# A change to a kernel

A Trainium2 kernel in raw Bass. Each change is traced through the code before it is run; then its result is given, and at the end why.

## The inputs

From the reference program:

~~~python
kernel_name = 'mk_flamingo_gated_d2_seqx_r4_644b22'
~~~

The reference program's inputs, by name, type and shape:

~~~text
x: float32 [8, 256, 256]
ctx_1024: float32 [8, 77, 256]
g_xattn: float32 [2]
g_ffn: float32 [2]
L0_xattn_Wq: float32 [256, 256]
L0_xattn_Wkv: float32 [512, 256]
L0_xattn_Wout: float32 [256, 256]
L0_xattn_bout: float32 [256]
L0_ffn_w1: float32 [8, 256, 704]
L0_ffn_w3: float32 [8, 256, 704]
L0_ffn_w2: float32 [8, 704, 256]
L1_xattn_W_q: float32 [256, 256]
L1_xattn_b_q: float32 [256]
L1_xattn_W_k: float32 [256, 256]
L1_xattn_b_k: float32 [256]
L1_xattn_W_v: float32 [256, 256]
L1_xattn_b_v: float32 [256]
L1_xattn_W_o: float32 [256, 256]
L1_xattn_b_o: float32 [256]
L1_ffn_ln_g: float32 [256]
L1_ffn_ln_b: float32 [256]
L1_ffn_Wr: float32 [256, 7]
L1_ffn_W1: float32 [7, 256, 1024]
L1_ffn_W3: float32 [7, 256, 1024]
L1_ffn_W2: float32 [7, 1024, 256]
L1_ffn_W1s: float32 [256, 1024]
L1_ffn_W3s: float32 [256, 1024]
L1_ffn_W2s: float32 [1024, 256]
~~~

## The kernel

This version passes the check below. Parts that the changes do not touch are left out, as marked.

~~~python
from contextlib import ExitStack
import numpy as np
import concourse.bass as bass
from concourse import mybir
ALU = mybir.AluOpType
ACT = mybir.ActivationFunctionType
F32 = mybir.dt.float32
F32R = mybir.dt.float32r
I32 = mybir.dt.int32
AX_X = mybir.AxisListType.X
P = 128
B, S, D = 8, 256, 256
KT = D // P
HALVES = S // P
T = B * HALVES
KV, H, HD = 77, 16, 16
# ... lines 17 to 20 left out
E0, F0 = 8, 704
C0 = S // E0
M0 = 6
E1, F1, CAP = 7, 1024, 732
FT = F1 // P
# ... lines 26 to 29 left out
PIECE = 512
Q, K, V, O = range(4)
def flamingo_program(nc, x, ctx_t, attn_w, rows, cols, gates, router_w, w_first, w_second, xe, ye, v_d, out):
    with ExitStack() as scope:
        def sem(name):
            return scope.enter_context(nc.semaphore(name))
# ... lines 36 to 38 left out
        def sb(name, shape, dt=F32):
            size = int(np.prod(shape[1:])) * 4
            t = nc.alloc_sbuf_tensor_at(name, shape, dt, offset=place[0])
            place[0] += size + (-size) % 64
            return t
        xs = sb("residual", [P, T, D])
        act_hi = sb("act_hi", [P, KT, B * S], F32R)
        act_lo = sb("act_lo", [P, KT, B * S], F32R)
        raw = sb("raw", [P, 9, PIECE])
        w_hi = sb("w_hi", [P, 12, PIECE], F32R)
        w_lo = sb("w_lo", [P, 12, PIECE], F32R)
        yh = sb("yh", [P, B, HALVES * D])
        ident = sb("ident", [P, P])
        before = sb("before", [P, P])
        ones = sb("ones", [P, P])
        head_mask = sb("head_mask", [P, HT])
        neg_half = sb("neg_half", [P, HALVES])
        eps_tile = sb("eps", [P, HALVES])
        row = sb("row", [P, 5, D])
        bias_cols = sb("bias_cols", [P, 2, 2, KT])
        gate = sb("gate", [P, 4])
# ... lines 60 to 65 stand in the diff
        ctx_all = sb("ctx_all", [P, KT, B * KV])
        kb = sb("kb", [P, 2, KT, SC])
        v_rows = sb("v_rows", [P, 2, D])
        v_blk = sb("v_blk", [P, KT * PT, P])
        prob = [sb(f"prob{u}", [P, PT * P]) for u in range(4)]
        prob_t = sb("prob_t", [P, KT * PT, S])
        first_hidden_end = phase + 3 * PIECE * 4 + (FT + M0) * CAP * 4
# ... lines 73 to 77 left out
        silu = sb("silu", [P, 2, PIECE])
        prod = sb("prod", [P, PIECE])
# ... lines 80 to 82 left out
        xn2 = sb("xn2", [P, HALVES, D])
# ... lines 84 to 93 left out
        stats2 = sb("stats2", [P, HALVES, 6])
        mv2 = sb("mv2", [P, HALVES, 2])
        rstd2 = sb("rstd2", [P, HALVES])
        stats3 = sb("stats3", [P, HALVES, 6])
        mv3 = sb("mv3", [P, HALVES, 2])
        rstd3 = sb("rstd3", [P, HALVES])
        q_t = sb("q_t", [P, KT, S])
# ... lines 101 to 103 left out
        xe_hi = sb("xe_hi", [P, KT, CAP], F32R)
        xe_lo = sb("xe_lo", [P, KT, CAP], F32R)
        eq = sb("eq", [P, T, E1])
# ... lines 107 to 114 stand in the diff
        den = sb("den", [P, T])
        gates12 = sb("gates12", [P, 2, T])
        pos = sb("pos", [P, 2 * T])
        first = sb("first", [P, 2 * T])
        keep = sb("keep", [P, 2 * T])
        slot = sb("slot", [P, 2 * T])
        slot_put = sb("slot_put", [P, 2 * T], I32)
        slot_get = sb("slot_get", [P, 2 * T], I32)
        weight = sb("weight", [P, 2 * T])
        end_ffn = place[0]
        yh_rows = yh[:].rearrange("p b n -> p (b n)")
# ... lines 126 to 134 left out
        bank = [psum(f"bank{i}", [P, 512]) for i in range(2)]
        score = [psum(f"score{i}", [P, 1024]) for i in range(2)]
        bank_p = [psum(f"bank_p{i}", [P, 512]) for i in range(2)]
        banks = [bank[0][:], bank[1][:], score[0][:, 0:512], score[0][:, 512:], score[1][:, 0:512], score[1][:, 512:],
                 bank_p[0][:], bank_p[1][:]]
        x_first, x_rest, small_in, zero_out = sem("x_first"), sem("x_rest"), sem("small_in"), sem("zero_out")
        wk_in, wa_in, ctx_in, ctx_all_in = sem("wk_in"), sem("wa_in"), sem("ctx_in"), sem("ctx_all_in")
        v_out, v_pad = sem("v_out"), sem("v_pad")
        v_in = [sem(f"v_in{i}") for i in range(KT)]
        raw_in = [sem(f"raw_in{i}") for i in range(9)]
        consts, masked, zeros, v_zero, tanh_done = sem("consts"), sem("masked"), sem("zeros"), sem("v_zero"), sem("tanh_done")
        bias_done = sem("bias_done")
        stats_done, mv_done, eps_done, rstd_done, xn_ready, xnt_psum, xnt_ready = (
            sem(n) for n in ("stats_done", "mv_done", "eps_done", "rstd_done", "xn_ready", "xnt_psum", "xnt_ready"))
        stats2_done, mv2_done, eps2_done, rstd2_done, xn2_ready, xn2t_psum, stage_ready, hi_ready, lo_ready = (
            sem(n) for n in ("stats2_done", "mv2_done", "eps2_done", "rstd2_done", "xn2_ready", "xn2t_psum",
# ... lines 151 to 157 stand in the diff
            sem(n) for n in ("s_psum", "max_done", "sub_done", "exp_done", "sum_done", "recip_done", "norm_done"))
        pt_psum, pt_ready, v_psum, v_ready, pv_psum, ot_ready, o_psum, x_new = (
            sem(n) for n in ("pt_psum", "pt_ready", "v_psum", "v_ready", "pv_psum", "ot_ready", "o_psum", "x_new"))
        x_ffn, xb_done = sem("x_ffn"), sem("xb_done")
        hi13, lo13, hi2, lo2, lo2_first = sem("hi13"), sem("lo13"), sem("hi2"), sem("lo2"), sem("lo2_first")
        gu_psum, silu_done, gu_free, hid_hi_done, hid_ready, tail_zero = (
            sem(n) for n in ("gu_psum", "silu_done", "gu_free", "hid_hi_done", "hid_ready", "tail_zero"))
        y0_psum, y0_done = sem("y0_psum"), sem("y0_done")
# ... lines 166 to 172 stand in the diff
        PIECES0 = M0 * E0
        SHARED_CHUNKS = B * S // PIECE
        EARLY = SHARED_CHUNKS // 2
        GU_SHARED = M0 * E0
        GU_ROUTED = GU_SHARED + FT * EARLY
        GU_LATE = GU_ROUTED + 2 * FT * E1
        STREAM = E1 + 2
        assert SLOTS * D % (P * B) == 0 and SLOTS * D // P // B <= B * HALVES * D
# ... lines 181 to 184 left out
        def piece13_slot_load(x1, f):
            return E0 + (2 * x1 if f < 4 else x1) + 1
        def piece2_slot_load(x1, j):
            return E0 + 2 * x1 + 2
        def settle(eng):
            eng.wait_ge(consts, 1)
# ... lines 191 to 194 left out
        def _(sp):
            def matrix(layer, w):
                return sp.dma_start(wa[:, :, w, :], attn_w[layer, :, :, w, :].rearrange("k p n -> p k n"))
            def place_values(b, g):
                sp.wait_ge(v_ready, g + 1)
                v_g = v_d[bass.ds(g, 1), :, :].rearrange("a k n -> (a k) n")
                sp.dma_start(v_g[0:KV, :], v_rows[0:KV, bass.ds(b % 2, 1), :].rearrange("p a d -> p (a d)")).then_inc(v_out, 16)
# ... lines 202 to 213 left out
            def zero_slots(b):
                sp.dma_start(zero_at[:, bass.ds(b * zero_w, zero_w)], yh_rows[:, 0:zero_w]).then_inc(zero_out, 16)
# ... lines 216 to 243 left out
            sp.dma_start(xs[:, 0:HALVES, :], x[:, 0:HALVES, :]).then_inc(x_first, 16)
# ... lines 245 to 251 left out
            sp.dma_start(row[:], rows).then_inc(small_in, 16)
            sp.dma_start(rw[:], router_w).then_inc(small_in, 16)
            sp.dma_start(xs[:, HALVES:, :], x[:, HALVES:, :]).then_inc(x_rest, 16)
# ... lines 255 to 273 left out
            for m in range(M0):
                sp.wait_ge(lo13, M0 * (E0 - 1) + m + 1)
                sp.dma_start(raw[:, m, :], w_second[0, m]).then_inc(raw_in[m], 16)
            sp.wait_ge(x_new, B)
            for w in (Q, V, O):
                matrix(1, w).then_inc(wa_in, 16)
            sp.wait_ge(lo2, E0)
            sp.wait_ge(lo2_first, 2 * E0)
# ... lines 282 to 290 left out
            def pieces13(x1):
                for f in range(FT):
                    if f < 4:
                        sp.wait_ge(lo2, E0 + 4 * (x1 - 1) + f + 1)
# ... lines 295 to 306 left out
            sp.wait_ge(scattered, 16 * 2 * T)
# ... lines 308 to 327 left out
        def _(pe):
# ... lines 329 to 344 left out
            def norm_t(g):
                pe.wait_ge(xn_ready, g + 1)
                transpose4(bank[0], xn).then_inc(xnt_psum, 1)
            def norm2_t(g):
                pe.wait_ge(xn2_ready, g + 1)
                transpose4(bank[0], xn2).then_inc(xn2t_psum, 1)
# ... lines 351 to 400 left out
            def attention_step(layer, b, n):
                g = b + B * layer
                start = layer == 0 and n == 0
                settled = n is None or n >= 2
# ... lines 405 to 423 left out
                if n != B - 1:
                    if not settled:
                        pe.wait_ge(v_ready, g + 1)
                    else:
                        pe.wait_ge(stage_ready, g - 1)
                        if layer == 1:
                            pe.wait_ge(logit_done, b - 1)
# ... lines 431 to 434 left out
                if n != B - 1:
                    if n != 0:
                        pe.wait_ge(x_new, g)
                    queries(g + 1)
                    values(g + 1)
            def attention(layer):
# ... lines 441 to 452 left out
                pe.wait_ge(x_new, g)
# ... lines 454 to 456 left out
                if layer == 1:
                    pe.wait_ge(logit_done, B - 2)
# ... lines 459 to 461 left out
                    route_logits(g - 1, B - 2)
                weighted_values(g, 1)
# ... lines 464 to 474 stand in the diff
                    pe.wait_ge(hi13, M0 * e + m + 1)
                    pe.wait_ge(lo13, M0 * e + m + 1)
                    pe.wait_ge(gu_free, M0 * e + m + 1)
                    for gu in range(2 if m < M0 - 1 else 1):
                        for kt in range(KT):
                            c = kt * (2 * P if m < M0 - 1 else P) + gu * P
                            rhs = [a[:, kt, :].rearrange("p (b s) -> p b s", s=S)[:, :, bass.ds(e * C0, C0)] for a in (act_hi, act_lo)]
                            last = mm3(banks[2 + m % 3][:, gu * S:(gu + 1) * S], w_hi[:, m, c:c + P], w_lo[:, m, c:c + P],
# ... lines 483 to 515 left out
            def shared_gate_up(c, f):
                n = shared_base(c) + f
                pe.wait_ge(gu_free, n + 2)
                gate_up(n, f, PIECE, *([a[:, kt, c * PIECE:(c + 1) * PIECE] for kt in range(KT)] for a in (act_hi, act_lo)))
# ... lines 520 to 523 left out
            def shared_weights(entry):
                pe.wait_ge(hi13, PIECES0 + FT * (entry + 1))
                pe.wait_ge(lo13, PIECES0 + FT * (entry + 1))
            def shared_down_weights(entry):
                pe.wait_ge(hi2, 3 * E0 + 4 * (entry + 1))
                pe.wait_ge(lo2, E0 + 4 * (entry + 1))
            def shared(c):
                for f in range(FT):
                    shared_gate_up(c, f)
                shared_down_weights(0 if c < EARLY else STREAM - 1)
                for j in range(4):
                    shared_down(c, j)
# ... lines 536 to 545 left out
            def expert(e, last_one):
# ... lines 547 to 559 left out
                pe.wait_ge(hi2, 3 * E0 + 4 * (e + 1) + 4)
                pe.wait_ge(lo2, E0 + 4 * (e + 1) + 4)
# ... lines 562 to 567 left out
            attention(0)
            pe.wait_ge(lo_ready, B)
            pe.wait_ge(hi_ready, B)
# ... lines 571 to 592 stand in the diff
            pe.wait_ge(ys_done, 4 * EARLY)
            expert(0, False)
            with pe.Fori(1, E1 - 1) as e:
                expert(e, False)
            expert(E1 - 1, True)
            shared_weights(STREAM - 1)
            pe.wait_ge(yr_copied, TT * E1)
            shared(2)
            shared(3)
        @block.scalar
        def _(act):
            def split13(slot_f, n_load, at, width=PIECE):
                act.wait_ge(raw_in[slot_f], 16 * n_load)
                nc.scalar.activation(w_hi[:, at, 0:width], raw[:, slot_f, 0:width], ACT.Copy).then_inc(hi13, 1)
            def split2(slot_j, n_load, at):
                act.wait_ge(raw_in[slot_j], 16 * n_load)
                nc.scalar.activation(w_hi[:, at, :], raw[:, slot_j, :], ACT.Copy).then_inc(hi2, 1)
# ... lines 610 to 616 left out
            def norm_t(g):
                act.wait_ge(xnt_psum, g + 1)
                nc.scalar.activation(xn_t[:].rearrange("p k s -> p (k s)"), bank[0][:], ACT.Copy).then_inc(xnt_ready, 1)
            def norm2_t(g, first):
                act.wait_ge(xn2t_psum, g + 1)
                if not first:
                    act.wait_ge(lo_ready, g)
                    act.wait_ge(hi_ready, g)
                nc.scalar.activation(stage[:].rearrange("p k s -> p (k s)"), bank[0][:], ACT.Copy).then_inc(stage_ready, 1)
            def high(g, b):
                act.wait_ge(stage_ready, g + 1)
                nc.scalar.activation(act_hi[:, :, bass.ds(b * S, S)], stage[:], ACT.Copy).then_inc(hi_ready, 1)
# ... lines 629 to 634 left out
            def exps(g, u):
                act.wait_ge(sub_done, 4 * g + u + 1)
                pv = prob[u][:, 0:SC]
                nc.scalar.activation(pv, pv, ACT.Exp).then_inc(exp_done, 1)
            def probs_t(g, u):
                dt, qt = divmod(u, 2)
                for grp, (j, n) in enumerate(((0, 3), (3, 2))):
                    act.wait_ge(pt_psum, 8 * g + 2 * u + grp + 1)
                    at = dt * PT + j
                    nc.scalar.activation(prob_t[:, at:at + n, qt * P:(qt + 1) * P],
                                         bank_p[grp][:, 0:n * P].rearrange("p (j n) -> p j n", j=n), ACT.Copy).then_inc(pt_ready, 1)
            def out_t(g):
                act.wait_ge(pv_psum, KT * g + KT)
                nc.scalar.activation(o_t[:].rearrange("p k s -> p (k s)"), bank[1][:], ACT.Copy).then_inc(ot_ready, 1)
            def attention_step(layer, b, n):
                g = b + B * layer
                settled = n is None or n >= 2
                exps(g, 0)
# ... lines 653 to 658 stand in the diff
                if settled:
                    high(g - 2, b - 2)
                exps(g, 2)
# ... lines 662 to 666 left out
                if layer == 0 and settled:
                    p = bass.ds(b - 2, 1)
                    nc.scalar.activation(w_hi[:, p, :], raw[:, p, :], ACT.Copy).then_inc(hi13, 1)
                if n != B - 1:
                    norm_t(g + 1)
                exps(g, 3)
# ... lines 673 to 678 stand in the diff
                norm_t(B * layer)
                queries(layer, B * layer)
                if layer == 1:
                    act.wait_ge(y0_psum, E0)
# ... lines 683 to 687 left out
                    attention_step(layer, 2, 2)
                with act.Fori(3 if layer == 0 else 2, B - 1) as b:
                    attention_step(layer, b, None)
# ... lines 691 to 696 stand in the diff
                out_t(g)
# ... lines 698 to 703 stand in the diff
                act.wait_ge(gu_psum, n + 1)
                act.wait_ge(gu_free, n + 2)
                nc.scalar.activation(silu[0:rows_n, buf, 0:width], src, ACT.Silu).then_inc(silu_done, 1)
            def first_layer(e, i, part):
                for m in range(M0):
                    src = banks[2 + m % 3]
                    silu_of(M0 * e + m, m % 2, src[:, 0:S] if m < M0 - 1 else src[0:64, 0:S], P if m < M0 - 1 else 64, S)
                    if m < 3:
                        split2(M0 + m, e + 1, M0 + m)
                    split13(m, e + 2, m)
                act.wait_ge(y0_psum, e + 1)
                for h in range(HALVES):
                    for j in range(B // HALVES):
# ... lines 717 to 729 stand in the diff
                        split2(f, piece2_slot_load(STREAM - 1, f), FT + f)
            def expert(e, last_one):
                for hf in range(2):
                    for f in range(FT):
                        silu_of(GU_ROUTED + 2 * FT * e + FT * hf + f, f % 2, banks[2 + 2 * (f % 2)][:, 0:HC], P, HC)
                        if hf == 0 and f < 4:
                            split2(f, piece2_slot_load(e + 1, f), FT + f)
# ... lines 737 to 742 left out
            def slots_hi(e, hf):
                for kt in range(KT):
                    act.wait_ge(xet_psum, 4 * e + KT * hf + kt + 1)
                    nc.scalar.activation(xe_hi[:, kt, hf * HC:(hf + 1) * HC], bank[kt][:, 0:HC], ACT.Copy).then_inc(xe_hi_done, 1)
# ... lines 747 to 749 left out
            act.wait_ge(zero_out, 16 * B)
            per = E0 // HALVES
            with act.Fori(0, HALVES) as part:
# ... lines 753 to 761 stand in the diff
            with act.Fori(0, E1 - 1) as e:
                expert(e, False)
            expert(E1 - 1, True)
            shared(2)
            shared(3)
        @block.vector
        def _(dve):
# ... lines 769 to 771 left out
            def row_stats(src, st, st_sem, m, m_sem, g):
                for h in range(HALVES):
# ... lines 774 to 792 left out
            def normalise(src, dst, m, r, r_sem, done, g):
                dve.wait_ge(r_sem, g + 1)
                for h in range(HALVES):
                    last = nc.vector.tensor_scalar(dst[:, h, :], src(h), m[:, h, 0:1], r[:, h:h + 1], ALU.subtract, ALU.mult)
                last.then_inc(done, 1)
            def norm(layer, b, first):
# ... lines 799 to 801 left out
                normalise(lambda h: xs_row(b, h), xn, mv, rstd, rstd_done, xn_ready, g)
            def norm2(layer, b, g, first):
                if not first:
                    dve.wait_ge(xn2t_psum, g)
# ... lines 806 to 813 stand in the diff
                                               op0=ALU.mult, op1=ALU.add).then_inc(x_ffn, 1)
            def of_heads(p):
                return p[:, 0:SC].rearrange("p (n h) -> p h n", h=HT)
            def max_sub(g, u, start):
# ... lines 818 to 822 left out
                nc.vector.tensor_tensor(by_row(prob[u]), by_row(score[u % 2]), mx[:, u].unsqueeze(1).to_broadcast([P, KV, HT]),
                                        ALU.subtract).then_inc(sub_done, 1)
            def sums(g, u):
                dve.wait_ge(exp_done, 4 * g + u + 1)
                nc.vector.tensor_reduce(total[:, u], of_heads(prob[u]), AX_X, ALU.add).then_inc(sum_done, 1)
                dve.wait_ge(sum_done, 4 * g + u + 1)
                nc.vector.reciprocal(recip[:, u], total[:, u]).then_inc(recip_done, 1)
            def values(layer, b, n):
# ... lines 831 to 835 left out
                ins = (nc.vector.tensor_tensor(o, bank[0][0:KV, 0:D], row[0:KV, 2, :], ALU.add) if layer == 1
                       else nc.vector.tensor_copy(o, bank[0][0:KV, 0:D]))
                ins.then_inc(v_ready, 1)
            def add_attention(layer, b, g):
# ... lines 840 to 842 left out
                nc.vector.scalar_tensor_tensor(out=two, in0=bank[1][:], scalar=tanh_gate[:, layer:layer + 1], in1=two,
                                               op0=ALU.mult, op1=ALU.add).then_inc(x_new, 1)
            def norm2_stats(b, g, first):
                dve.wait_ge(x_new, g + 1)
                if not first:
                    dve.wait_ge(xn2_ready, g)
# ... lines 849 to 854 left out
            def keep_logits(b):
                dve.wait_ge(logit_psum, b + 1)
                nc.vector.tensor_copy(logits[:, bass.ds(b * HALVES, HALVES), :],
                                      bank[0][:, 0:HALVES * 8].rearrange("p (h e) -> p h e", h=HALVES)).then_inc(logit_done, 1)
            def attention_step(layer, b, n):
                g = b + B * layer
                start = layer == 0 and n == 0
                settled = n is None or n >= 2
# ... lines 863 to 874 left out
                if layer == 1 and settled:
# ... lines 876 to 884 left out
                    if layer == 1:
                        norm3_stats(b - 1)
# ... lines 887 to 893 stand in the diff
                nc.vector.memset(v_blk[:], 0.0).then_inc(v_zero, 1)
            def attention(layer):
                if layer == 1:
                    dve.wait_ge(y0_done, E0 + 1)
# ... lines 898 to 911 left out
                add_attention(layer, B - 1, g)
                norm2_stats(B - 1, g, False)
# ... lines 914 to 920 stand in the diff
                dve.wait_ge(hid_ready, n) if not isinstance(n, int) or n > 0 else None
                nc.vector.tensor_tensor(prod[0:rows_n, 0:width], silu[0:rows_n, buf, 0:width], up, ALU.mult).then_inc(gu_free, 1)
# ... lines 923 to 925 left out
                nc.vector.tensor_tensor(hid_lo[0:rows_n, f, at:at + width], prod[0:rows_n, 0:width],
                                        hid_hi[0:rows_n, f, at:at + width].bitcast(F32), ALU.subtract).then_inc(hid_ready, 1)
            def first_layer(e):
                for m in range(M0):
                    src = banks[2 + m % 3]
                    up = src[:, S:2 * S] if m < M0 - 1 else src[64:P, 0:S]
                    hidden(M0 * e + m, m % 2, up, P if m < M0 - 1 else 64, 0, m, S)
                    if 2 <= m <= 3:
                        j = m - 1
                        dve.wait_ge(hi2, 3 * e + j + 1)
                        nc.vector.tensor_tensor(w_lo[:, M0 + j, :], raw[:, M0 + j, :], w_hi[:, M0 + j, :].bitcast(F32),
                                                ALU.subtract).then_inc(lo2_first, 1)
            def shared_hidden(c, f):
                n = (GU_SHARED + FT * c if c < EARLY else GU_LATE + FT * (c - EARLY)) + f
                hidden(n, f % 2, banks[2 + 2 * (f % 2) + 1], P, 0, f, PIECE)
            def shared_add(c, j):
                dve.wait_ge(ys_psum, 4 * c + j + 1)
                two = xs[:, 4 * c + j, :]
                nc.vector.scalar_tensor_tensor(out=two, in0=bank_p[j % 2][:, 0:D], scalar=tanh_gate[:, 3:4], in1=two,
                                               op0=ALU.mult, op1=ALU.add).then_inc(ys_done, 1)
            def shared(c):
                for f in range(FT):
                    shared_hidden(c, f)
                for j in range(4):
                    shared_add(c, j)
            def slots_lo(e, hf):
                for kt in range(KT):
                    dve.wait_ge(xe_hi_done, 4 * e + KT * hf + kt + 1)
                    nc.vector.tensor_tensor(xe_lo[:, kt, hf * HC:(hf + 1) * HC], bank[kt][:, 0:HC],
                                            xe_hi[:, kt, hf * HC:(hf + 1) * HC].bitcast(F32), ALU.subtract).then_inc(xe_ready, 1)
            def expert(e, last_one):
                for hf in range(2):
                    for f in range(FT):
                        hidden(GU_ROUTED + 2 * FT * e + FT * hf + f, f % 2, banks[2 + 2 * (f % 2) + 1][:, 0:HC], P, hf * HC, f, HC)
# ... lines 960 to 967 left out
                    nc.vector.tensor_copy(y_out[:, j, :], bank_p[j % 2][0:TR, 0:D]).then_inc(yr_copied, 1)
            def routing_choices():
# ... lines 970 to 981 stand in the diff
                w_bc = order_w[:].unsqueeze(1).to_broadcast(wide)
                for c in range(2):
                    src = lv if c == 0 else cand[:]
                    step(nc.vector.tensor_reduce(top[:, c, :], src, AX_X, ALU.max))
                    step(nc.vector.tensor_tensor(eq[:], src, top[:, c, :].unsqueeze(2).to_broadcast(wide), ALU.is_equal))
                    step(nc.vector.tensor_tensor(eq[:], eq[:], w_bc, ALU.mult))
                    step(nc.vector.tensor_reduce(best[:], eq[:], AX_X, ALU.max))
                    step(nc.vector.tensor_tensor(pick[:, c], w_bc, best[:].unsqueeze(2).to_broadcast(wide), ALU.is_equal))
                    if c == 0:
                        step(nc.vector.scalar_tensor_tensor(out=cand[:], in0=pick[:, 0], scalar=-3.0e38, in1=lv, op0=ALU.mult, op1=ALU.add))
                nc.vector.tensor_tensor(e_dif[:], top[:, 1, :], top[:, 0, :], ALU.subtract).then_inc(e_done, 1)
                flat = pick[:].rearrange("p c t e -> p (c t) e")
                step(nc.vector.memset(cum[0][:, 0, :], 0.0))
                step(nc.vector.tensor_copy(cum[0][:, 1:, :], flat[:, 0:2 * T - 1, :]))
                d, at = 1, 0
                while d < 2 * T:
                    a, o = cum[at], cum[1 - at]
                    step(nc.vector.tensor_copy(o[:, 0:d, :], a[:, 0:d, :]))
                    ins = nc.vector.tensor_tensor(o[:, d:, :], a[:, d:, :], a[:, 0:2 * T - d, :], ALU.add)
                    d, at = 2 * d, 1 - at
                    if d >= 2 * T:
                        ins.then_inc(route, 1)
# ... lines 1004 to 1010 stand in the diff
                    ins.then_inc(added, 1)
                    dve.wait_ge(added, steps[0])
                flat = pick[:].rearrange("p c t e -> p (c t) e")
                dve.wait_ge(pos_psum, 1)
                step(nc.vector.tensor_tensor(cum[0][:], bank[0][:, 0:2 * T * E1].rearrange("p (g e) -> p g e", e=E1), flat, ALU.mult))
                step(nc.vector.tensor_reduce(pos[:], cum[0][:], AX_X, ALU.add))
                step(nc.vector.tensor_tensor(cum[0][:], flat, base_e[:].unsqueeze(1).to_broadcast([P, 2 * T, E1]), ALU.mult))
                step(nc.vector.tensor_reduce(first[:], cum[0][:], AX_X, ALU.add))
                step(nc.vector.tensor_scalar(keep[:], pos[:], float(CAP), None, ALU.is_lt))
                step(nc.vector.tensor_tensor(slot[:], pos[:], first[:], ALU.add))
                step(nc.vector.scalar_tensor_tensor(out=pos[:], in0=slot[:], scalar=-float(2 * SLOTS), in1=keep[:], op0=ALU.add, op1=ALU.mult))
                step(nc.vector.tensor_scalar(slot_put[:], pos[:], float(2 * SLOTS), None, ALU.add))
                step(nc.vector.tensor_tensor(slot_get[:], slot[:], keep[:], ALU.mult))
                dve.wait_ge(e_done, 2)
                step(nc.vector.tensor_scalar(den[:], e_dif[:], 1.0, None, ALU.add))
                step(nc.vector.reciprocal(gates12[:, 0, :], den[:]))
                step(nc.vector.tensor_tensor(gates12[:, 1, :], gates12[:, 0, :], e_dif[:], ALU.mult))
                nc.vector.scalar_tensor_tensor(out=weight[:], in0=gates12[:].rearrange("p c t -> p (c t)"), scalar=tanh_gate[:, 3:4],
                                               in1=keep[:], op0=ALU.mult, op1=ALU.mult).then_inc(slots_ready, 1)
# ... lines 1030 to 1032 left out
            for layer in range(2):
                last = nc.vector.tensor_scalar(row[:, layer, :], row[:, layer, :], tanh_gate[:, layer:layer + 1], None, ALU.mult)
            last.then_inc(bias_done, 1)
            attention(0)
            for t in (hid_hi, hid_lo):
                last = nc.vector.memset(t[64:P, M0 - 1, 0:S].bitcast(F32), 0.0)
            last.then_inc(tail_zero, 1)
            dve.wait_ge(tail_zero, 1)
            dve.wait_ge(zero_out, 16 * B)
            dve.sem_inc(gu_free, 3)
            dve.sem_inc(y0_done, 1)
# ... lines 1044 to 1054 stand in the diff
            slots_lo(0, 0)
            slots_lo(0, 1)
            expert(0, False)
            with dve.Fori(1, E1 - 1) as e:
                expert(e, False)
            expert(E1 - 1, True)
            def add_routed(t):
                for k in range(2):
                    if k == 1:
                        dve.wait_ge(added, steps[0] + t + 1)
                    ins = nc.vector.scalar_tensor_tensor(out=xs[:, t, :], in0=yg(k, t), scalar=weight[:, k * T + t:k * T + t + 1],
                                                         in1=xs[:, t, :], op0=ALU.mult, op1=ALU.add)
                    ins.then_inc(added if k == 0 else final, 1)
            shared(2)
            dve.wait_ge(slots_ready, 1)
            dve.wait_ge(ys_done, 4 * (EARLY + 1))
# ... lines 1071 to 1082 left out
        def _(pool):
            def rstd_of(m, r, eps_sem, r_sem, g, m_sem):
                pool.wait_ge(m_sem, g + 1)
                nc.gpsimd.tensor_tensor(r[:], m[:, :, 1], eps_tile[:], ALU.add).then_inc(eps_sem, 1)
                pool.wait_ge(eps_sem, g + 1)
                nc.gpsimd.tensor_tensor(r[:], r[:], neg_half[:], ALU.pow).then_inc(r_sem, 1)
            def add_out_bias(layer, b):
                pool.wait_ge(xn_ready, b + B * layer + 1)
# ... lines 1091 to 1106 stand in the diff
                    settle(pool)
                for dt in range(KT):
                    last = nc.gpsimd.tensor_tensor(
                        kb[:, b % 2, dt, :].rearrange("p (n h) -> p n h", h=HT),
                        k_t[:, dt, bass.ds(b * KV, KV)].unsqueeze(2).to_broadcast([P, KV, HT]),
                        head_mask[:].unsqueeze(1).to_broadcast([P, KV, HT]), ALU.mult)
                last.then_inc(kb_ready, 1)
            def normalise_probs(g, u):
                pool.wait_ge(recip_done, 4 * g + u + 1)
                nc.gpsimd.tensor_tensor(by_row(prob[u]), by_row(prob[u]), recip[:, u].unsqueeze(1).to_broadcast([P, KV, HT]),
                                        ALU.mult).then_inc(norm_done, 1)
            def act_low(b, g):
                pool.wait_ge(hi_ready, g + 1)
                settle(pool)
                nc.gpsimd.tensor_tensor(act_lo[:, :, bass.ds(b * S, S)], stage[:], act_hi[:, :, bass.ds(b * S, S)].bitcast(F32),
                                        ALU.subtract).then_inc(lo_ready, 1)
            def low(slot_f, at):
                return nc.gpsimd.tensor_tensor(w_lo[:, at, :], raw[:, slot_f, :], w_hi[:, at, :].bitcast(F32), ALU.subtract)
            def attention_step(layer, b, n):
                g = b + B * layer
                settled = n is None or n >= 2
# ... lines 1128 to 1135 left out
                if settled:
# ... lines 1137 to 1140 left out
                if layer == 0 and settled:
                    p = bass.ds(b - 2, 1)
                    pool.wait_ge(hi13, b - 1)
                    settle(pool)
                    nc.gpsimd.tensor_tensor(w_lo[:, p, :].rearrange("p a n -> p (a n)"), raw[:, p, :].rearrange("p a n -> p (a n)"),
                                            w_hi[:, p, :].rearrange("p a n -> p (a n)").bitcast(F32), ALU.subtract).then_inc(lo13, 1)
                if n != 0:
                    rstd_of(mv2, rstd2, eps2_done, rstd2_done, g - 1, mv2_done)
# ... lines 1149 to 1155 stand in the diff
                pool.wait_ge(kt_ready, layer + 1)
                keys_blocked(0, B * layer)
                attention_step(layer, 0, 0)
                attention_step(layer, 1, 1)
                with pool.Fori(2, B - 1) as b:
                    attention_step(layer, b, None)
# ... lines 1162 to 1171 stand in the diff
                low(slot_f, at).then_inc(lo13, 1)
            def low2(n, slot_j, at):
                pool.wait_ge(hi2, n + 1)
                low(slot_j, at).then_inc(lo2, 1)
# ... lines 1176 to 1180 left out
            def expert(e):
                for f in range(4):
                    low2(3 * E0 + 4 * (e + 1) + f, f, FT + f)
                for f in range(FT):
                    low13(PIECES0 + FT * (e + 2) + f, f, f)
            for t in (ident, before, ones):
# ... lines 1187 to 1192 stand in the diff
                                    base=0, channel_multiplier=1).then_inc(masked, 1)
            nc.gpsimd.affine_select(out=before[:], in_=before[:], pattern=[[1, P]], compare_op=ALU.is_gt, fill=0.0,
                                    base=0, channel_multiplier=-1).then_inc(masked, 1)
            nc.gpsimd.affine_select(out=head_mask[:], in_=head_mask[:], pattern=[[-HD, HT]], compare_op=ALU.is_ge, fill=0.0,
                                    base=0, channel_multiplier=1).then_inc(masked, 1)
            pool.wait_ge(masked, 3)
            nc.gpsimd.affine_select(out=head_mask[:], in_=head_mask[:], pattern=[[HD, HT]], compare_op=ALU.is_ge, fill=0.0,
                                    base=HD - 1, channel_multiplier=-1).then_inc(masked, 1)
            nc.gpsimd.memset(yh[:], 0.0).then_inc(zeros, 1)
            pool.wait_ge(masked, 4)
            pool.wait_ge(bias_done, 1)
            attention(0)
# ... lines 1205 to 1212 stand in the diff
            for k in range(2 * T):
                t = k % T
                nc.gpsimd.indirect_dma_start(
                    out=xe, out_offset=bass.IndirectOffsetOnAxis(ap=slot_put[:, k:k + 1], axis=0),
                    in_=yh[:, t // HALVES, t % HALVES * D:(t % HALVES + 1) * D], in_offset=None,
# ... lines 1218 to 1220 left out
            with pool.Fori(0, E1) as e:
                expert(e)
            for j in range(4):
                low2(3 * E0 + 4 * (STREAM - 1) + j, j, FT + j)
            pool.wait_ge(y_stored, 16 * E1)
# ... lines 1226 to 1231 left out
def kernel(**inputs):
# ... lines 1233 to 1275 left out
    ins = [nc.dram_tensor(k, v.shape, F32, kind="ExternalInput").ap() for k, v in arrays.items()]
# ... lines 1277 to 1283 left out
~~~

## The check

Each version is built for the chip and then run in the instruction-level simulator with its race detector on. The run must end, and the outputs must be finite and agree with the reference within bounds. A version can fail by a data race, a semaphore race, a deadlock, NaN or inf, wrong values, a read of memory that it has not written, or a refusal by the build. The simulator fills memory that was never written with NaN and refuses most reads of bytes that still belong to an earlier tile.

## Change 1, to the kernel above

~~~diff
--- before.py
+++ after.py
@@ -60,6 +60,8 @@
         tanh_gate = sb("tanh_gate", [P, 4])
         rw = sb("rw", [P, KT, 8])
         logits = sb("logits", [P, T, 8])
+        order_w = sb("order_w", [P, E1])
+        base_e = sb("base_e", [P, E1])
         phase = place[0]
         xn = sb("xn", [P, HALVES, D])
         xn_t = sb("xn_t", [P, KT, S])
@@ -107,8 +109,6 @@
         cand = sb("cand", [P, T, E1])
         pick = sb("pick", [P, 2, T, E1])
         cum = [sb(f"cum{i}", [P, 2 * T, E1]) for i in range(2)]
-        order_w = sb("order_w", [P, E1])
-        base_e = sb("base_e", [P, E1])
         top = sb("top", [P, 2, T])
         best = sb("best", [P, T])
         e_dif = sb("e_dif", [P, T])
@@ -151,7 +151,6 @@
                              "stage_ready", "hi_ready", "lo_ready"))
         y_ready, stats3_done, mv3_done, eps3_done, rstd3_done, h_step = (
             sem(n) for n in ("y_ready", "stats3_done", "mv3_done", "eps3_done", "rstd3_done", "h_step"))
-        h_normed = sem("h_normed")
         logit_psum, logit_done = sem("logit_psum"), sem("logit_done")
         k_psum, kt_ready, kb_ready, q_psum, qt_ready = (sem(n) for n in ("k_psum", "kt_ready", "kb_ready", "q_psum", "qt_ready"))
         s_psum, max_done, sub_done, exp_done, sum_done, recip_done, norm_done = (
@@ -166,7 +165,7 @@
         ys_psum, ys_done = sem("ys_psum"), sem("ys_done")
         xe_load, xet_psum, xe_hi_done, xe_ready = sem("xe_load"), sem("xet_psum"), sem("xe_hi_done"), sem("xe_ready")
         yr_psum, yr_copied, y_stored = sem("yr_psum"), sem("yr_copied"), sem("y_stored")
-        route, e_done, pos_psum, slots_ready = sem("route"), sem("e_done"), sem("pos_psum"), sem("slots_ready")
+        choice, route, e_done, pos_psum, slots_ready = sem("choice"), sem("route"), sem("e_done"), sem("pos_psum"), sem("slots_ready")
         scattered, rows_kept = sem("scattered"), sem("rows_kept")
         gathered = [sem(f"gathered{i}") for i in range(4)]
         added, final, stored = sem("added"), sem("final"), sem("stored")
@@ -464,11 +463,18 @@
                 project_out(g)
                 if layer == 0:
                     keys(1)
+                else:
+                    shared_weights(0)
+                    pe.wait_ge(lo_ready, B + PIECE // S)
+                    pe.wait_ge(hi_ready, B + PIECE // S)
+                    for f in range(3):
+                        shared_gate_up(0, f)
                 pe.wait_ge(stage_ready, g)
                 if layer == 1:
                     pe.wait_ge(logit_done, B - 1)
                 norm2_t(g)
                 if layer == 1:
+                    shared_gate_up(0, 3)
                     route_logits(g, B - 1)
             def first_layer(e):
                 for m in range(M0):
@@ -571,22 +577,18 @@
             with pe.Fori(0, E0) as e:
                 first_layer(e)
             attention(1)
-            pe.wait_ge(lo_ready, 2 * B)
-            pe.wait_ge(hi_ready, 2 * B)
-            shared_weights(0)
-            pe.wait_ge(logit_done, B)
-            pe.wait_ge(x_new, 2 * B)
-            for f in range(FT):
+            for f in range(4, FT):
                 shared_gate_up(0, f)
-                if f == 1:
-                    pe.wait_ge(route, 1)
-                    pick_v = pick[:].rearrange("p c t e -> p (c t e)")
-                    nc.tensor.matmul(bank[0][:, 0:2 * T * E1], before[:], pick_v, start=True, stop=False)
-                    nc.tensor.matmul(bank[0][:, 0:2 * T * E1], ones[:], cum[1][:].rearrange("p g e -> p (g e)"),
-                                     start=False, stop=True).then_inc(pos_psum, 1)
+            pe.wait_ge(route, 1)
+            pick_v = pick[:].rearrange("p c t e -> p (c t e)")
+            nc.tensor.matmul(bank[0][:, 0:2 * T * E1], before[:], pick_v, start=True, stop=False)
+            nc.tensor.matmul(bank[0][:, 0:2 * T * E1], ones[:], cum[1][:].rearrange("p g e -> p (g e)"),
+                             start=False, stop=True).then_inc(pos_psum, 1)
             shared_down_weights(0)
             for j in range(4):
                 shared_down(0, j)
+            pe.wait_ge(lo_ready, 2 * B)
+            pe.wait_ge(hi_ready, 2 * B)
             shared(1)
             slots_t(0, 0)
             slots_t(0, 1)
@@ -653,6 +655,8 @@
                 if n != 0:
                     probs_t(g - 1, 2)
                     probs_t(g - 1, 3)
+                if layer == 1 and settled:
+                    keep_rows(b - 2, g - 2)
                 if settled:
                     norm2_t(g - 2, layer == 0 and n == 2)
                 exps(g, 1)
@@ -673,6 +677,13 @@
                 probs_t(g, 1)
                 if n != B - 1:
                     queries(layer, g + 1)
+                elif layer == 1:
+                    for j in range(4):
+                        split2(j, piece2_slot_load(0, j), FT + j)
+            def keep_rows(b, g):
+                act.wait_ge(xn2_ready, g + 1)
+                nc.scalar.activation(yh[:, bass.ds(b, 1), :].rearrange("p a n -> p (a n)"),
+                                     xn2[:].rearrange("p h d -> p (h d)"), ACT.Copy).then_inc(rows_kept, 1)
             def attention(layer):
                 if layer == 0:
                     keys(0)
@@ -691,6 +702,8 @@
                 attention_step(layer, B - 1, B - 1)
                 g = B * layer + B - 1
                 probs_t(g, 2)
+                if layer == 1:
+                    keep_rows(B - 2, g - 1)
                 norm2_t(g - 1, False)
                 probs_t(g, 3)
                 high(g - 1, B - 2)
@@ -698,6 +711,10 @@
                 if layer == 0:
                     act.wait_ge(kb_ready, B)
                     keys(1)
+                else:
+                    for f in range(3):
+                        shared_silu(0, f)
+                    keep_rows(B - 1, g)
                 norm2_t(g, False)
                 high(g, B - 1)
             def silu_of(n, buf, src, rows_n, width):
@@ -717,13 +734,12 @@
                         last = nc.scalar.activation(
                             yh[i * C0:(i + 1) * C0, h * (B // HALVES) + j, bass.ds(part * D, D)], bank_p[h][j * C0:(j + 1) * C0, 0:D], ACT.Copy)
                 last.then_inc(y0_done, 1)
+            def shared_silu(c, f):
+                base = GU_SHARED + FT * c if c < EARLY else GU_LATE + FT * (c - EARLY)
+                silu_of(base + f, f % 2, banks[2 + 2 * (f % 2)], P, PIECE)
             def shared(c):
-                base = GU_SHARED + FT * c if c < EARLY else GU_LATE + FT * (c - EARLY)
                 for f in range(FT):
-                    silu_of(base + f, f % 2, banks[2 + 2 * (f % 2)], P, PIECE)
-                    if c == 0 and f == 1:
-                        act.wait_ge(e_done, 1)
-                        nc.scalar.activation(e_dif[:], e_dif[:], ACT.Exp).then_inc(e_done, 1)
+                    shared_silu(c, f)
                     if c == EARLY - 1:
                         split13(f, piece13_slot_load(1, f), f)
                     if c == EARLY and f < 4:
@@ -753,9 +769,10 @@
                 for i in range(per):
                     first_layer(per * part + i, i, part)
             attention(1)
-            for j in range(4):
-                split2(j, piece2_slot_load(0, j), FT + j)
-            shared(0)
+            for f in range(3, FT):
+                shared_silu(0, f)
+            act.wait_ge(e_done, 1)
+            nc.scalar.activation(e_dif[:], e_dif[:], ACT.Exp).then_inc(e_done, 1)
             shared(1)
             slots_hi(0, 0)
             slots_hi(0, 1)
@@ -806,8 +823,17 @@
                 if layer == 1 and not (isinstance(b, int) and b == 0):
                     dve.wait_ge(rows_kept, b)
                 normalise(lambda h: xs_row(b, h), xn2, mv2, rstd2, rstd2_done, xn2_ready if layer == 0 else y_ready, g)
-            def norm3(b):
-                normalise(lambda h: xn2[:, h, :], xn2, mv3, rstd3, rstd3_done, h_normed, b)
+            def norm3(b, g):
+                for h in range(HALVES):
+                    last = nc.vector.scalar_tensor_tensor(out=xn2[:, h, :], in0=xn2[:, h, :], scalar=mv3[:, h, 0:1], in1=row[:, 3, :],
+                                                          op0=ALU.subtract, op1=ALU.mult)
+                last.then_inc(h_step, 1)
+                dve.wait_ge(rstd3_done, b + 1)
+                dve.wait_ge(h_step, b + 1)
+                for h in range(HALVES):
+                    last = nc.vector.scalar_tensor_tensor(out=xn2[:, h, :], in0=xn2[:, h, :], scalar=rstd3[:, h:h + 1], in1=row[:, 4, :],
+                                                          op0=ALU.mult, op1=ALU.add)
+                last.then_inc(xn2_ready, 1)
             def add_first_layer(b):
                 two = xs[:, bass.ds(b * HALVES, HALVES), :].rearrange("p a d -> p (a d)")
                 nc.vector.scalar_tensor_tensor(out=two, in0=yh[:, bass.ds(b, 1), :].rearrange("p a n -> p (a n)"), scalar=tanh_gate[:, 2:3], in1=two,
@@ -887,7 +913,7 @@
                 if more:
                     values(layer, b + 1, None if n is None else n + 1)
                 if layer == 1 and n != 0:
-                    norm3(b - 1)
+                    norm3(b - 1, g - 1)
             def clear_attention():
                 for p in prob:
                     nc.vector.memset(p[:, SC:], 0.0)
@@ -914,7 +940,10 @@
                 norm2(layer, B - 1, g, False)
                 if layer == 1:
                     norm3_stats(B - 1)
-                    norm3(B - 1)
+                    shared_hidden(0, 0)
+                    norm3(B - 1, g)
+                    for f in range(1, 4):
+                        shared_hidden(0, f)
                     keep_logits(B - 1)
             def hidden(n, buf, up, rows_n, at, f, width):
                 dve.wait_ge(silu_done, n + 1)
@@ -970,12 +999,8 @@
                 steps = [0]
                 def step(ins):
                     steps[0] += 1
-                    ins.then_inc(added, 1)
-                    dve.wait_ge(added, steps[0])
-                for e in range(E1):
-                    nc.vector.memset(order_w[:, e:e + 1], float(E1 - e))
-                    last = nc.vector.memset(base_e[:, e:e + 1], float(CAP * e))
-                step(last)
+                    ins.then_inc(choice, 1)
+                    dve.wait_ge(choice, steps[0])
                 dve.wait_ge(logit_done, B)
                 lv = logits[:, :, 0:E1]
                 wide = [P, T, E1]
@@ -1004,7 +1029,6 @@
                     else:
                         step(ins)
                 assert at == 1
-                return steps
             def routing_slots(steps):
                 def step(ins):
                     steps[0] += 1
@@ -1044,11 +1068,11 @@
             with dve.Fori(0, E0) as e:
                 first_layer(e)
             attention(1)
-            steps = routing_choices()
-            for f in range(FT):
+            routing_choices()
+            for f in range(4, FT):
                 shared_hidden(0, f)
-                if f == 2:
-                    routing_slots(steps)
+            steps = [0]
+            routing_slots(steps)
             for j in range(4):
                 shared_add(0, j)
             shared(1)
@@ -1091,16 +1115,6 @@
                 settle(pool)
                 two = xs[:, bass.ds(b * HALVES, HALVES), :]
                 nc.gpsimd.tensor_tensor(two, two, row[:, layer, :].unsqueeze(1).to_broadcast([P, HALVES, D]), ALU.add).then_inc(xb_done, 1)
-            def gain_and_bias(b, g):
-                wide = [P, HALVES, D]
-                pool.wait_ge(h_normed, b + 1)
-                nc.gpsimd.tensor_tensor(xn2[:], xn2[:], row[:, 3, :].unsqueeze(1).to_broadcast(wide), ALU.mult).then_inc(h_step, 1)
-                pool.wait_ge(h_step, b + 1)
-                nc.gpsimd.tensor_tensor(xn2[:], xn2[:], row[:, 4, :].unsqueeze(1).to_broadcast(wide), ALU.add).then_inc(xn2_ready, 1)
-                pool.wait_ge(xn2_ready, g + 1)
-                settle(pool)
-                nc.gpsimd.tensor_copy(yh[:, bass.ds(b, 1), :].rearrange("p a n -> p (a n)"),
-                                      xn2[:].rearrange("p h d -> p (h d)")).then_inc(rows_kept, 1)
             def keys_blocked(b, g):
                 if not isinstance(g, int) or g >= 2:
                     pool.wait_ge(s_psum, 4 * g - 4)
@@ -1149,7 +1163,6 @@
                 normalise_probs(g, 3)
                 if layer == 1 and n != 0:
                     rstd_of(mv3, rstd3, eps3_done, rstd3_done, b - 1, mv3_done)
-                    gain_and_bias(b - 1, g - 1)
             def attention(layer):
                 rstd_of(mv, rstd, eps_done, rstd_done, B * layer, mv_done)
                 add_out_bias(layer, 0)
@@ -1162,10 +1175,14 @@
                 attention_step(layer, B - 1, B - 1)
                 g = B * layer + B - 1
                 act_low(B - 2, g - 1)
+                if layer == 1:
+                    for j in range(2):
+                        low2(3 * E0 + j, j, FT + j)
                 rstd_of(mv2, rstd2, eps2_done, rstd2_done, g, mv2_done)
                 if layer == 1:
                     rstd_of(mv3, rstd3, eps3_done, rstd3_done, B - 1, mv3_done)
-                    gain_and_bias(B - 1, g)
+                    for j in range(2, 4):
+                        low2(3 * E0 + j, j, FT + j)
                 act_low(B - 1, g)
             def low13(n, slot_f, at):
                 pool.wait_ge(hi13, n + 1)
@@ -1187,6 +1204,9 @@
                 nc.gpsimd.memset(t[:], 1.0)
             nc.gpsimd.memset(head_mask[:], float(HD) ** -0.5)
             nc.gpsimd.memset(eps_tile[:], EPS)
+            for e in range(E1):
+                nc.gpsimd.memset(order_w[:, e:e + 1], float(E1 - e))
+                nc.gpsimd.memset(base_e[:, e:e + 1], float(CAP * e))
             nc.gpsimd.memset(neg_half[:], -0.5).then_inc(consts, 1)
             pool.wait_ge(consts, 1)
             nc.gpsimd.affine_select(out=ident[:], in_=ident[:], pattern=[[-1, P]], compare_op=ALU.is_equal, fill=0.0,
@@ -1205,8 +1225,6 @@
             with pool.Fori(0, E0) as e:
                 first_layer(e)
             attention(1)
-            for j in range(4):
-                low2(3 * E0 + j, j, FT + j)
             pool.wait_ge(slots_ready, 1)
             pool.wait_ge(rows_kept, B)
             pool.wait_ge(zero_out, 16 * B)
~~~

### Trace

1. Hunks in order.
- `order_w`, `base_e` ([P, 7]) move above `phase`; their memsets move from DVE to Pool, before `consts`.
- `h_normed` is removed, `choice` added.
- PE, tail of `attention(1)`: `shared_gate_up(0, 0..2)` after `project_out(g)`, `(0, 3)` after `norm2_t(g)`; banks 2 to 5, `act_hi`, `act_lo`, `w_hi`, `w_lo`.
- PE main: f = 4..7, then the `pos_psum` matmuls into `bank[0]`. The waits `logit_done >= B` and `x_new >= 2B` go; `lo_ready`, `hi_ready >= 16` move before `shared(1)`.
- ACT: `keep_rows` (reads `xn2`, writes `yh`, increments `rows_kept`); `split2` of w_hi 8..11 moves into step n = 7; `shared_silu(0, 0..2)` in the tail; the `e_dif` Exp follows f = 7.
- DVE: `norm3` is two `scalar_tensor_tensor` passes (`h_step`, `xn2_ready`); `shared_hidden(0, 0..3)` in the tail; `routing_choices` counts on `choice`; `routing_slots` restarts `added` at 0.
- Pool: `gain_and_bias` is removed; `low2(24..27)` moves into the tail.

2. Is `xn2` ordered through the new `norm3`? Take b = 3, g = 11. The first pass reads `mv3` as a pointer scalar and `xn2` with no wait of its own. `norm3_stats(b - 1)` precedes it; its waits are left out. The removed version read both after `r_sem`, and Pool raises `rstd3_done` only after `mv3_done`. The new first pass runs before `dve.wait_ge(rstd3_done, b + 1)`. The Trainium skill, VectorE: DVE Perf Modes, warns that a same-engine read-after-write needs a semaphore. Whether DVE itself waits on `mv3_done` or a later DVE semaphore before `norm3` is decided in left-out lines. This stays open. The second pass waits `h_step >= 4`; `h_step` gets one increment per b as before. `xn2_ready` reaches g + 1 = 12, the same count Pool gave. The value ((x − m)·gain)·rstd + bias equals the old product order up to rounding.

3. `keep_rows`. In step b = 2, g = 10: `keep_rows(0, 8)` waits `xn2_ready >= 9`, raised by `norm3(0, 8)` in DVE step b = 1. Steps 2..7 give rows 0..5, the tail rows 6 and 7: `rows_kept` ends at 8, matching `pool.wait_ge(rows_kept, B)`. The next overwrite of `xn2` is held by `dve.wait_ge(rows_kept, b)` in `norm2`. Does ACT overwrite `yh[:, b]` before `add_first_layer(b)` has read it? `xn2_ready` for b is raised later on DVE than the `x_ffn` add, which layer-1 attention of row b needs first; the chain `x_ffn`, `xn_ready`, `x_new`, `xn2_ready` orders it. ACT's own earlier `yh` writes are covered by `y0_done` in the same chain.

4. Can `rows_kept` deadlock? DVE `norm2(1, 1)` in step 2 needs `rows_kept >= 1`. ACT issues `keep_rows(0)` after `exps(10, 0)` and `probs_t(9, 2..3)`, directly before `norm2_t(8)`. `norm2` already waited `xn2t_psum >= 9`, and PE's transpose needs `xn2_ready >= 9`, the same condition as `keep_rows`. `exps(10, 0)` needs `max_sub(10, 0)`, whose place relative to `norm2` is left out. In the tail `norm2(1, 7)` needs 7, given by `keep_rows(6, 14)` after `probs_t(15, 2)`; DVE reaches it after `add_attention`, which needs `out_t(15)`, later on ACT. No cycle.

5. Tail order, g = 15. With n = 48 + f, `gu_free` stands at 3 + 48 = 51.
- PE f = 0 needs 50, f = 1 needs 51: free. `hi_ready >= 10` and `lo_ready >= 10` cover columns 0..511, rows b = 0, 1, which is all chunk 0 reads.
- f = 2 needs 52: DVE `shared_hidden(0, 0)`, after `norm2(1, 7)` and `norm3_stats(7)`. `norm2` needs `xn2t_psum >= 15`, issued by PE before `project_out` (left-out lines near 459, before `route_logits(g - 1)`), and Pool's `rstd2`, which follows `low2(24)`, `low2(25)`; those need `hi2 >= 26`, raised in ACT step 7.
- ACT silu f = 2 needs `gu_psum >= 51` and `gu_free >= 52`: met after the above.
- PE then waits `logit_done >= 7`; `keep_logits(6)` stands before `add_attention` or in left-out lines, and the old code made the same wait before `norm2_t(15)` fed DVE's last `keep_logits(7)`.
- PE `norm2_t(15)` needs `xn2_ready >= 16`: `norm3(7)`, after hidden 0. ACT `keep_rows(7)` needs the same, after silu 2, which does not depend on it.
- PE f = 3 needs 53: hidden 1, needing silu 1. ACT: `norm2_t(15)`, `high(15)`, then silu 3. DVE hidden 3 needs silu 3, then `keep_logits(7)` needs `route_logits`, which needs only `stage_ready`-type waits on ACT. The chain completes.
- PE f = 4 needs 54 (hidden 2), f = 5 needs 55 (hidden 3), f = 6 and 7 need hidden 4 and 5, after `routing_choices`, which needs only `logit_done >= 8`. ACT Exp waits `e_done >= 1` after silu 7; `routing_slots` waits `pos_psum`, issued after f = 7 with `route` already raised.

6. PSUM. Gate-up writes banks 2..5, the `score` tiles. Are the last score reads finished? `project_out(15)` follows `weighted_values`, downstream of `norm_done`, `exp_done`, `sub_done` of all four u, so `max_sub` has completed; PE's waits there are left out but required by the dataflow. `bank[0]` for the position matmul: `route` follows `dve.wait_ge(logit_done, B)`, which replaces the removed PE wait. `shared_add(0, j)` on `xs` follows `dve.wait_ge(x_new, 16)` in `norm2_stats`.

7. Aliased SBUF. `first_hidden_end = phase + 3 * PIECE * 4 + (FT + M0) * CAP * 4` shows that `silu`, `prod` and the hidden buffers start at `phase`, over attention tiles (among them `xn`, `xn_t`, `ctx_all`, `kb`, `v_rows`, `v_blk`, `prob`, `prob_t`). The first write, silu 0, needs `gu_psum >= 49`, a matmul completing after `project_out(15)`; matmuls complete in program order. All score, transpose and weighted-value readers precede it. `xn2`, `stats*`, `q_t` are declared after those; where `o_t`, `stage`, `wa` lie is left out. Routing tiles are first written after hidden 3, later than PE's attention reads. The move adds 128 bytes before `phase`.

8. `split2` into `w_hi[:, 8..11]` in ACT step 7. First-layer readers of slots 6..8 finished at `act.wait_ge(y0_psum, E0)`. Loads into `raw` 0..3 are gated on SP, left out, and were needed for `shared_down_weights(0)`; they depend on `lo13` from Pool's first layer, not on attention 1's end, so far as printed. `hi2` counts 25..28 keep their order; `low2` waits n + 1. `lo2` runs 9..12, meeting `shared_down_weights(0)`.

9. `order_w`, `base_e`: Pool writes them before the memset carrying `consts`. DVE reads them much later; the ordering goes through `consts`, `masked` and every later Pool semaphore DVE waits on. They lie below `phase`, so no attention tile overwrites them. `added` starts at 0 in `routing_slots`, 12 steps, and `add_routed` uses the new `steps[0]` = 12, plus t + 1.

10. No certain fault shows. The riskiest new access is the early write of `silu` and the hidden buffers over attention tiles, closed by `act.wait_ge(gu_psum, n + 1)` behind `project_out(g)`. A possible race on `mv3` in `norm3` rests on left-out lines. The forecast is a pass.

Verdict before the run: it passes the check (chance of passing: 62 in 100).

### Result

The version failed with a data race.

~~~text
RaceCondition: Single-core race (core 0)
READ(mv3_101) without proper synchronization with prior op WRITE(mv3_101) which is DVE instruction #499, but this READ is only synchronized with DVE instructions through #498.
Prior Instruction I-5908 : DVE BNStatsAggregate wait:S[stats3_done]>=1 out=[dt.float32@mv3_101_set:[[4, 128], [1, 2]]] in=[dt.float32@stats3_100_set:[[12, 128], [1, 6]]] 
Current Instruction I-5913 : DVE TensorScalarPtr out=[dt.float32@xn2_86_set:[[512, 128], [1, 256]]] in=[dt.float32@xn2_86_set:[[512, 128], [1, 256]], dt.float32@mv3_101_set:[[4, 128], [1, 1]], dt.float32@row_62_set+768:[[1280, 128], [1, 256]]] op0=AluOpType.subtract reverse0=False op1=AluOpType.mult reverse1=False apply_transpose=False is_tensor_scalar_addr=False is_scalar_tensor_tensor=True is_tensor_tensor_scan=False negate_second_output=False 
~~~

## Trying a fix

Step 2 left this open. `I-5913`, the first pass of `norm3`, reads `mv3` with DVE known only through #498, while #499, the `BNStatsAggregate` `I-5908`, writes it. A DVE wait on `mv3_done`, with the count `b + 1` that Pool uses, must precede that pass.

~~~diff
--- before.py
+++ after.py
@@ -825,4 +825,5 @@
                 normalise(lambda h: xs_row(b, h), xn2, mv2, rstd2, rstd2_done, xn2_ready if layer == 0 else y_ready, g)
             def norm3(b, g):
+                dve.wait_ge(mv3_done, b + 1)
                 for h in range(HALVES):
                     last = nc.vector.scalar_tensor_tensor(out=xn2[:, h, :], in0=xn2[:, h, :], scalar=mv3[:, h, 0:1], in1=row[:, 3, :],
~~~

`mv3_done` is raised on DVE ahead of `norm3`, and Pool already takes `b + 1` of it as complete statistics, so the wait closes the read and cannot stall on another engine. The second pass has its own waits on `rstd3_done` and `h_step`. The remaining risk is a fault that this early stop hid: the earlier hidden-buffer writes over attention tiles, or the shortened Pool chain in the tail, where left-out lines fix the addresses. Chance of passing: 66 in 100.

The patched version passed the check.

The run confirms that the `mv3_done` wait cures the fault and that neither feared hidden fault stops the check; the patched version was not run on a chip. That DVE raises `mv3_done` rested on left-out lines. The patch keeps the split: the first pass still need not await Pool's `rstd3`. Moving `dve.wait_ge(rstd3_done, b + 1)` to the head of `norm3` would also serve, but the first pass would then await it.

## Why change 1 failed

The message and the Trainium skill, VectorE: DVE Perf Modes, point to the rule: on VectorE a same-engine read-after-write needs a wait or an explicit drain. Before the change, `normalise` opened with `dve.wait_ge(r_sem, g + 1)`, and Pool raised that semaphore after its own wait on the statistics. In the measurements on that page one intervening DVE op removed the stale read; whether one always intervenes here rests on left-out lines, so harm on a chip is unsettled.

The trace in hindsight. Step 2 found the fault and cited the same-engine rule, then wrote "This stays open", allowing that a left-out line might make DVE wait on `mv3_done`. Step 10 went wrong: "A possible race on `mv3` in `norm3` rests on left-out lines. The forecast is a pass." That rested the verdict on an unseen wait.

The printed code leaned the other way. The only printed consumer of `mv3_done` is Pool's `rstd_of`. In the passing kernel the `rstd3_done` wait already covered the read, so DVE had no need of its own wait, and the diff adds none. This access should have ranked first, with a data race as the forecast. Step 10 named the `silu` write as the riskiest access instead; the patched version keeps that write unchanged. The counts in steps 3, 5, 8 and 9 hold.

To carry over. When a change splits a helper and moves its opening wait later, list every operand read before the wait's new place. Each one whose write only that wait ordered, on another engine or on the same one, such as a statistic used as a pointer scalar on VectorE, needs a visible wait before the read (on its producer's semaphore, or on one that is raised only after the write is complete) or, for a write on the same engine, an explicit drain.
